# A change to a kernel

A Trainium2 kernel in raw Bass. Each change is traced through the code before it is run; then its result is given, and at the end why.

## The inputs

The reference program's inputs, by name, type and shape:

~~~text
x: float32 [3125, 64]
src: int32 [103125]
dst: int32 [103125]
edge_attr_64: float32 [103125, 64]
L0_gnn_enc_node_w: float32 [64, 64]
L0_gnn_enc_node_b: float32 [64]
L0_gnn_enc_edge_w: float32 [64, 64]
L0_gnn_enc_edge_b: float32 [64]
L0_gnn_ln_g: float32 [4, 64]
L0_gnn_ln_b: float32 [4, 64]
L0_gnn_mlp1_w: float32 [4, 64, 128]
L0_gnn_mlp1_b: float32 [4, 128]
L0_gnn_mlp_ln_g: float32 [4, 128]
L0_gnn_mlp_ln_b: float32 [4, 128]
L0_gnn_mlp2_w: float32 [4, 128, 64]
L0_gnn_mlp2_b: float32 [4, 64]
L0_gnn_t: float32 [4]
~~~

## The kernel

This version passes the check below. Parts that the changes do not touch are left out, as marked.

~~~python
import concourse.bass as bass
from concourse import mybir
from contextlib import ExitStack
P = 128
F = 64
HID = 128
LAYERS = 4
NODES = 3125
EDGES = 103125
NT = -(-NODES // P)
NP_ROWS = NT * P
HALVES = 2
CH = 1024
KT = CH // P
BANK = 512
SLOTS = 3
XS = 4
SQ = 32
NSQ = CH // SQ
FB = F // SQ
NSTORE = P // SQ
EA = -(-EDGES // HALVES)
EB = EDGES - EA
COLS = -(-EA // BANK) * BANK
NBLK = -(-COLS // CH)
TAIL = [512, 512, 256, 128, 128]
WIDTHS = [CH] * ((COLS - sum(TAIL)) // CH) + TAIL
STARTS = [sum(WIDTHS[:_c]) for _c in range(len(WIDTHS))]
NCH = len(WIDTHS)
ROWS = P // HALVES
RC = COLS // ROWS
SKIP = (COLS - EA) // P
BOUNDARY_ROW = NBLK * CH * HALVES
ZERO_ROW = BOUNDARY_ROW + 1
TABLE_ROWS = BOUNDARY_ROW + 2
EPS_MSG = 1e-7
LN_EPS = 1e-5
BIG = 1.5e38
FAR = 1 << 20
GROUPS = [(0, 4), (21, 4), (4, 4), (17, 4), (8, 3), (14, 3), (11, 3)]
NG = len(GROUPS)
TG = 4
H0_GROUPS = [(0, 7), (7, 7), (14, 7), (21, 4)]
KEY_SLOTS = 3
KEEP_CHUNKS = 2
KEEP_SLOTS = 2
NKEEP = (NCH - len(TAIL) + 1) // KEEP_CHUNKS + 1
GB = 5
PIECES_1H = NT // GB
SPLIT = 2
PARTS = [(0, SPLIT), (SPLIT, GB)]
HOT_SLOTS = 2
BIT_SLOTS = 3
WAITS_OF = [[g for g in range(NCH) if g % 2 == s] for s in range(2)]
STORES_PER_LAYER = [16 * NSTORE * len(w) for w in WAITS_OF]
STORES_PER_LAYER[1] += 16
LAST_FULL = NCH - len(TAIL) - 1
FIRST_CHOSEN = [c for c in range(NCH) if (c % 2 == 0 or c % 8 == 5) and 2 <= c <= 48]
CHOSEN = [0] + FIRST_CHOSEN
BUILD_SLOT = {0: 50}
BANKS = sorted(set(FIRST_CHOSEN + CHOSEN), key=lambda c: BUILD_SLOT.get(c, c))
BANK_SLOTS = [BUILD_SLOT.get(c, c) for c in BANKS]
NB1H = len(BANKS)
PART_SCALE = [2.0 ** 14, 2.0 ** 13, 2.0 ** 11, 2.0 ** 7, 2.0 ** -1]
BANK_COLS = HALVES * BANK
SUB = NB1H * BANK_COLS // P
assert ROWS * RC == COLS and sum(n for _, n in GROUPS) == NT and sum(n for _, n in H0_GROUPS) == NT
def width(c):
    return WIDTHS[c]
def tiles(c):
    return width(c) // P
def turned_by_pe(c):
    return c > LAST_FULL
def first_tile(c):
    return SKIP if c == 0 else 0
def chosen(layer):
    return FIRST_CHOSEN if layer == 0 else CHOSEN
def bank_of(c):
    return BANKS.index(c)
def bank_built_for(slot):
    return BANK_SLOTS.index(slot) if slot in BANK_SLOTS else None
def parts_built_in(c):
    built = [(bank_built_for(c + 2), 1), (bank_built_for(c + 3), 0)]
    if c == 0:
        built = [(bank_built_for(2), 0)] + built
    return [(n, part) for n, part in built if n is not None]
def pieces_before(layer, c):
    past = len(FIRST_CHOSEN) + (layer - 1) * len(CHOSEN) if layer > 0 else 0
    return GB * (past + sum(k < c for k in chosen(layer)))
def hot_slot(c):
    return CHOSEN.index(c) % HOT_SLOTS
def loads_before(layer, c):
    per_layer = sum(hot_slot(k) == hot_slot(c) for k in CHOSEN)
    return (layer - 1) * per_layer + CHOSEN.index(c) // HOT_SLOTS
def gathered_tiles(layer, c):
    return BANK // P if c in chosen(layer) else tiles(c)
def block_of(c):
    return STARTS[c] // CH, STARTS[c] % CH
def attr_place(c):
    blk, at = block_of(c)
    if width(c) == CH:
        return blk * P, 0, P
    return blk * P + at * HALVES // CH * F, at * HALVES % CH, F
def keep_block(c):
    return min(c // KEEP_CHUNKS, NKEEP - 1)
def keep_chunks(b):
    return range(b * KEEP_CHUNKS, (b + 1) * KEEP_CHUNKS if b < NKEEP - 1 else NCH)
GATHERS_UP_TO = []
for _g in range(LAYERS * NCH):
    _c = _g % NCH
    GATHERS_UP_TO.append((GATHERS_UP_TO[_g - SLOTS] if _g >= SLOTS else 0) + HALVES * (gathered_tiles(_g // NCH, _c) - first_tile(_c)))
assert sum(WIDTHS) == COLS and NCH % SLOTS == 0 and NCH % 2 == 0 and NT % GB == 0 and SUB * P == NB1H * BANK_COLS
assert all(tiles(c) == KT for c in BANKS) and min(BANK_SLOTS) >= 2 and SKIP < BANK // P
def gnn_kernel(nc, x_nodes, x_t, dst_stream, src_tiles, src_banks, attr_t, enc_node_w, enc_node_b, enc_edge_w, enc_edge_b,
               ln_g, ln_b, mlp1, mlp_ln_g, mlp_ln_b, mlp2_w, mlp2_b, t_in,
               z_table, rows_table, keep_dram, keys_dram, bits_dram, one_hot_dram, out):
    f32, i32, u8 = mybir.dt.float32, mybir.dt.int32, mybir.dt.uint8
    bf16, fp8 = mybir.dt.bfloat16, mybir.dt.float8e5
    ALU, ACT, AX = mybir.AluOpType, mybir.ActivationFunctionType, mybir.AxisListType
    dst_now = [dst_stream[h, 1:1 + COLS].rearrange("(r c) -> r c", c=RC) for h in range(HALVES)]
    dst_before = [dst_stream[h, 0:COLS].rearrange("(r c) -> r c", c=RC) for h in range(HALVES)]
    keep_stream = [keep_dram[h:h + 1, :] for h in range(HALVES)]
    z_rows = z_table.rearrange("(t p) f -> p t f", p=P)
    rows_by_chunk = rows_table[0:BOUNDARY_ROW, :].rearrange("(c b i h) (f e) -> c (h f) i b e", c=NBLK, i=SQ, h=HALVES, f=FB)
    def stored_rows(c, n, part):
        p0 = part * SQ
        row = STARTS[c] * HALVES
        return rows_table[row:row + n * P * HALVES, :].rearrange("(k p h) e -> p k (h e)", p=P, h=HALVES)[p0:p0 + SQ]
    with ExitStack() as ctx:
        def sb(name, shape, dt=f32):
            return ctx.enter_context(nc.sbuf_tensor(name, shape, dt))
        def slots(name, n, shape, dt=f32):
            return [sb(f"{name}{s}", shape, dt) for s in range(n)]
        def sem(name):
            return ctx.enter_context(nc.semaphore(name))
        def sems(name, n):
            return [sem(f"{name}{s}") for s in range(n)]
# ... lines 138 to 170 left out
        rows_all = sb("rows_all", [P, 2, NSQ, 2, SQ])
        rows = [rows_all[:, s] for s in range(2)]
        rows_by_tile = [rows_all[:, s].rearrange("p b q j -> p (b q j)").rearrange("p (k e) -> p k e", e=HALVES * 2 * F) for s in range(2)]
# ... lines 174 to 185 left out
        BW = BANK_COLS // 4
        HOT_WORDS = PIECES_1H * GB * BANK_COLS // 4
        N_SHARED, N_AGG, N_BITS = 4 * TG * HID + 4 * TG * F, NT * 2 * F, (PIECES_1H + 1) * BW
# ... lines 189 to 191 left out
        hot = [one_hot, between[:, 0:HOT_WORDS].bitcast(fp8).rearrange("p (k i c) -> p k i c", i=PIECES_1H, k=GB)]
        def carve(at, n, inner):
            return shared[:, at:at + TG * inner * n].rearrange("p (s t e) -> p s t e", s=n, e=inner)
        hid_all, nb_all = carve(0, 2, HID), carve(4 * TG * HID, 2, F)
# ... lines 196 to 254 left out
        X = [ctx.enter_context(nc.psum_tensor(f"X{s}", [P, CH], f32)) for s in range(XS)]
# ... lines 256 to 259 left out
        def ends_at(layer):
            return X[(layer + 1) * NCH % XS][0:1, :]
# ... lines 262 to 265 left out
        pool_set, ident_set, zero_stored = sem("pool_set"), sem("ident_set"), sem("zero_stored")
# ... lines 267 to 278 left out
        attr_landed, gathered, stored = sems("attr_landed", SLOTS), sems("gathered", SLOTS), sems("stored", 2)
        x_ready, msg_ready, tm_ready, pen_ready = sem("x_ready"), sem("msg_ready"), sem("tm_ready"), sem("pen_ready")
        first_max, run_max, last_max, shifted = sem("first_max"), sem("run_max"), sem("last_max"), sem("shifted")
        above_ready, exp_ready, below_ready, decay_ready = sem("above_ready"), sem("exp_ready"), sem("below_ready"), sem("decay_ready")
        weighted, den_ready, num_ready = sem("weighted"), sem("den_ready"), sem("num_ready")
        den_turned, rows_ready = sem("den_turned"), sem("rows_ready")
        pieces_turned, den_copied = sem("pieces_turned"), sem("den_copied")
# ... lines 286 to 296 left out
        N_X, N_DST, N_CONST, N_PARAM = 3, 6, 3, 7
        PREP_CHUNKS = range(1, 1 + NT)
        @block.sync
        def _(sp):
# ... lines 301 to 303 left out
            for h in range(HALVES):
                sp.dma_start(dnow[h * ROWS:(h + 1) * ROWS, :], dst_now[h]).then_inc(dst_landed, 16)
                sp.dma_start(dbef[h * ROWS:(h + 1) * ROWS, :], dst_before[h]).then_inc(dst_landed, 16)
                sp.dma_start(last_i[:, h:h + 1], dst_stream[h:h + 1, COLS:COLS + 1].broadcast_to([P, 1])).then_inc(dst_landed, 16)
            sp.dma_start(idx[:, :], src_tiles).then_inc(idx_landed, 16)
            sp.wait_ge(consts_set, 1)
# ... lines 310 to 312 left out
            def load_attr(g):
                if g >= SLOTS:
                    sp.wait_ge(attr_used, g - SLOTS + 1)
                c = g % NCH
                row, at, parts = attr_place(c)
                n = HALVES * min(width(c), BANK)
                sp.dma_start(attr[g % SLOTS][0:parts, 0:n], attr_t[row:row + parts, at:at + n])\
                    .then_inc(attr_landed[g % SLOTS], 16)
            def load_keep(k):
                layer, b = k // NKEEP, k % NKEEP
                if k >= KEEP_SLOTS:
                    layer_was, b_was = (k - KEEP_SLOTS) // NKEEP, (k - KEEP_SLOTS) % NKEEP
                    sp.wait_ge(pen_ready, layer_was * NCH + keep_chunks(b_was)[-1] + 1)
                at = STARTS[keep_chunks(b)[0]]
                n = sum(width(c) for c in keep_chunks(b))
                for h in range(HALVES):
                    sp.dma_start(keep8[k % KEEP_SLOTS][h * F:(h + 1) * F, 0:n],
                                 keep_stream[h][:, at:at + n].broadcast_to([F, n])).then_inc(keep_landed[k % KEEP_SLOTS], 16)
            def store_rows(layer, c, parts):
                g = layer * NCH + c
                blk, at = block_of(c)
                b0 = at // SQ
                n = NSQ - b0 if layer == 0 and c == NCH - 1 else width(c) // SQ
                sp.wait_ge(rows_ready, g + 1)
                if turned_by_pe(c):
                    k = n * SQ // P
                    for a in parts:
                        sp.dma_start(stored_rows(c, k, a), rows_by_tile[g % 2][a * SQ:(a + 1) * SQ, 0:k, :]).then_inc(stored[g % 2], 16)
                    return
                for a in parts:
                    sp.dma_start(rows_by_chunk[blk, a, :, b0:b0 + n, :],
                                 rows[g % 2][a * SQ:(a + 1) * SQ, 0:n].rearrange("i b q j -> i b (q j)")).then_inc(stored[g % 2], 16)
            def load_bits(n):
                if n == 0:
                    sp.wait_ge(bits_stored, 16)
                    sp.wait_ge(z_split, 1)
                if n >= BIT_SLOTS:
                    sp.wait_ge(narrowed, n - BIT_SLOTS + 1)
                sp.dma_start(bits_now[n % BIT_SLOTS].bitcast(u8).rearrange("p (r c) -> p r c", c=BANK_COLS),
                             bits_dram[:, n * BANK_COLS:(n + 1) * BANK_COLS].unsqueeze(0)
                             .broadcast_to([P, PIECES_1H + 1, BANK_COLS])).then_inc(bits_landed[n % BIT_SLOTS], 16)
            def store_part(n, part):
                a, b = PARTS[part]
                sp.wait_ge(built, n * GB + b)
                sp.dma_start(one_hot_dram[n * P:(n + 1) * P, a:b], one_hot[:, a:b]).then_inc(hot_stored[part], 16)
# ... lines 358 to 360 left out
            for h in range(HALVES):
                sp.dma_start(keep_stream[h][:, 0:COLS].rearrange("o (r c) -> (o r) c", c=RC),
                             keepc[h * ROWS:(h + 1) * ROWS, :]).then_inc(keep_stored, 16)
            for i, (t, n) in enumerate(H0_GROUPS):
# ... lines 365 to 388 left out
            sp.dma_start(lnb[:, :, :], ln_b.broadcast_to([P, LAYERS, F])).then_inc(params_landed, 16)
            sp.dma_start(rows_table[ZERO_ROW:ZERO_ROW + 1, :], zero_row[:, :]).then_inc(zero_stored, 16)
            loaded = 3
            for layer in range(LAYERS):
                for c in range(NCH):
                    g = layer * NCH + c
                    if c % KEEP_CHUNKS == 0 and c // KEEP_CHUNKS < NKEEP - 1 and layer * NKEEP + c // KEEP_CHUNKS >= 1:
                        load_keep(layer * NKEEP + c // KEEP_CHUNKS + KEEP_SLOTS - 1)
                    while loaded <= min(g + SLOTS + 2, (layer + 1) * NCH + SLOTS - 1, LAYERS * NCH - 1):
                        load_attr(loaded)
                        loaded += 1
                    if layer == 0:
                        for n, part in parts_built_in(c):
                            store_part(n, part)
                        n = bank_built_for(c + 2)
                        if n is not None and n + BIT_SLOTS < NB1H:
                            load_bits(n + BIT_SLOTS)
                    if layer == LAYERS - 1 and c == 0:
                        sp.wait_ge(built, NB1H * GB)
                        sp.dma_start(x_sb[:, :, :], x_nodes).then_inc(nodes_landed, 16)
                    store_rows(layer, c, range(NSTORE if c < NCH - 1 else NSTORE // 2))
                sp.wait_ge(ends_ready, layer + 1)
                sp.dma_start(rows_table[BOUNDARY_ROW:BOUNDARY_ROW + 1, :],
                             ends_row[:, :, :, :].rearrange("o f q j -> o (f q j)")).then_inc(stored[1], 16)
                if layer < LAYERS - 1:
                    load_keep((layer + 1) * NKEEP)
                    for i, (t, n) in enumerate(GROUPS):
                        if i < NG - 1:
                            sp.wait_ge(z_ready, layer * (NG - 1) + i + 1)
                        else:
                            sp.wait_ge(z_last, layer + 1)
                        sp.dma_start(z_rows[:, t:t + n, :], z_sb[:, t:t + n, :]).then_inc(z_stored, 16)
            out_rows = out[0:(NT - 1) * P, :].rearrange("(t p) f -> p t f", p=P)
            for i, (t, n) in enumerate(GROUPS):
                sp.wait_ge(fin_ready, i + 1)
                if t + n < NT:
                    sp.dma_start(out_rows[:, t:t + n, :], x_sb[:, t:t + n, :]).then_inc(out_stored, 16)
                else:
                    sp.dma_start(out_rows[:, t:t + n - 1, :], x_sb[:, t:t + n - 1, :]).then_inc(out_stored, 16)
                    sp.dma_start(out[(NT - 1) * P:NODES, :], x_sb[0:NODES - (NT - 1) * P, NT - 1, :]).then_inc(out_stored, 16)
            sp.wait_ge(out_stored, 16 * (NG + 1))
        @block.gpsimd
        def _(pool):
            nc.gpsimd.memset(ident[:, :], 0.0).then_inc(ident_set, 1)
            pool.wait_ge(ident_set, 1)
            nc.gpsimd.affine_select(out=ident[:, :], in_=ident[:, :], compare_op=ALU.not_equal, fill=1.0, base=0,
                                    pattern=[[-1, P]], channel_multiplier=1).then_inc(ident_set, 1)
            nc.gpsimd.iota(node_i[:, :], pattern=[[P, NT]], base=0, channel_multiplier=1).then_inc(pool_set, 1)
            nc.gpsimd.memset(gath[0][:, 0:SKIP * HALVES * F], 0.0).then_inc(pool_set, 1)
            pool.wait_ge(pool_set, 2)
            pool.wait_ge(ident_set, 2)
            def settle():
                pool.sem_inc(settled, 1)
            def gather_keys(i):
                if i == 0:
                    pool.wait_ge(rows_found, 1)
                    pool.wait_ge(keys_stored, 16)
                if i >= KEY_SLOTS:
                    pool.wait_ge(keys_counted, i - KEY_SLOTS + 1)
                settle()
                pool.indirect_dma_start(out=key_rows[i % KEY_SLOTS], out_offset=None, in_=keys_dram,
                                        in_offset=bass.IndirectOffsetOnAxis(ap=row_i[:, i:i + 1], axis=0))\
                    .then_inc(keys_gathered[i % KEY_SLOTS], 16)
            for layer in range(LAYERS):
                if layer == 0:
                    pool.wait_ge(idx_landed, 16)
                    pool.wait_ge(z_stored, 16 * len(H0_GROUPS))
                else:
                    pool.wait_ge(z_stored, 16 * (len(H0_GROUPS) + layer * NG))
                for c in range(NCH):
                    g = layer * NCH + c
                    s = g % SLOTS
                    if g >= SLOTS:
                        pool.wait_ge(x_ready, g - SLOTS + 1)
                    settle()
                    for n in range(first_tile(c) * HALVES, gathered_tiles(layer, c) * HALVES):
                        col = STARTS[c] // P * HALVES + n
                        pool.indirect_dma_start(out=gath[s][:, n * F:(n + 1) * F], out_offset=None, in_=z_table,
                                                in_offset=bass.IndirectOffsetOnAxis(ap=idx[:, col:col + 1], axis=0))\
                            .then_inc(gathered[s], 16)
                    if layer == 0 and c in PREP_CHUNKS:
                        gather_keys(c - PREP_CHUNKS[0])
                    if layer == 0 and c == PREP_CHUNKS[-1] + 5:
                        pool.wait_ge(col_ready, 1)
                        nc.gpsimd.tensor_reduce(out=tile_col[:, :], in_=col_f[:, :], axis=AX.C, op=ALU.max).then_inc(tile_col_ready, 1)
                if layer == 0:
                    pool.wait_ge(zero_stored, 16)
                    pool.wait_ge(pos_ready, 1)
                    pool.wait_ge(enough_ready, 1)
                    settle()
                    needed = [[pool.value_load(enough[0:1, s, i:i + 1], min_val=16 * NSTORE, max_val=STORES_PER_LAYER[s])
                               for s in range(2)] for i in range(NG)]
                def add_tiny(i):
                    t, n = GROUPS[i]
                    pool.wait_ge(agg_gathered[i], 16 * n * (layer + 1))
                    nc.gpsimd.tensor_scalar(agg_parts[:, t:t + n, :, 0, :], agg_parts[:, t:t + n, :, 0, :], 1e-16, None, ALU.add)\
                        .then_inc(nb_ready, 1)
                for i, (t0, n) in enumerate(GROUPS):
                    for s in range(2):
                        pool.wait_ge(stored[s], STORES_PER_LAYER[s] if layer == 0 else needed[i][s] + layer * STORES_PER_LAYER[s])
                    settle()
                    for t in range(t0, t0 + n):
                        pool.indirect_dma_start(out=agg[:, t, :], out_offset=None, in_=rows_table,
                                                in_offset=bass.IndirectOffsetOnAxis(ap=pos_i[:, t:t + 1], axis=0))\
                            .then_inc(agg_gathered[i], 16)
# ... lines 494 to 498 left out
                if layer < LAYERS - 1:
                    for i, (t, n) in enumerate(GROUPS[:-1]):
                        q = layer * NG + i
                        z = zn[q % 2][:, 0:n, :]
                        pool.wait_ge(zn_ready, layer * (NG - 1) + i + 1)
                        nc.gpsimd.tensor_tensor(z, z, lnb[:, layer:layer + 1, :].broadcast_to([P, n, F]), ALU.add)\
                            .then_inc(z_shifted, 1)
                        pool.wait_ge(z_shifted, layer * (NG - 1) + i + 1)
                        nc.gpsimd.tensor_scalar(z_sb[:, t:t + n, :], z, 0.0, None, ALU.max).then_inc(z_ready, 1)
            last = LAYERS - 1
            def shift_last(i):
                t, n = GROUPS[i]
                z = zn[(last * NG + i) % 2][:, 0:n, :]
                pool.wait_ge(zn_ready, last * (NG - 1) + i + 1)
                nc.gpsimd.tensor_tensor(z, z, lnb[:, last:last + 1, :].broadcast_to([P, n, F]), ALU.add).then_inc(z_shifted, 1)
            def centre_y(i):
                t, n = GROUPS[i]
                pool.wait_ge(mean3_ready, i + 1)
                nc.gpsimd.tensor_tensor(yn[i % 2][:, 0:n, :], zn[(last * NG + i) % 2][:, 0:n, :],
                                        mean3[i][:, 0:n].unsqueeze(2).broadcast_to([P, n, F]), ALU.subtract).then_inc(y_ready, 1)
            def scale_y(i):
                t, n = GROUPS[i]
                pool.wait_ge(rstd3_ready, i + 1)
                nc.gpsimd.tensor_tensor(x_sb[:, t:t + n, :], yn[i % 2][:, 0:n, :],
                                        rstd3[i][:, 0:n].unsqueeze(2).broadcast_to([P, n, F]), ALU.mult).then_inc(fin_ready, 1)
            for i in range(NG + 2):
                if 1 <= i <= NG:
                    if i >= 3:
                        pool.wait_ge(fin_ready, i - 2)
                    centre_y(i - 1)
                if i < NG:
# ... lines 530 to 533 left out
        def _(pe):
            pe.wait_ge(x_landed, 16 * N_X)
            pe.wait_ge(consts_set, 3)
            for i, (t0, n) in enumerate(H0_GROUPS):
                for t in range(t0, t0 + n):
                    last = nc.tensor.matmul(h0_bank[i][:, (t - t0) * F:(t - t0 + 1) * F], xT[:, t * P:(t + 1) * P],
                                            enc_node[:, :], start=True, stop=True)
                last.then_inc(h0_ready, 1)
            pe.wait_ge(diag_ready, 1)
            nc.tensor.matmul(conv_bank[0][:, 0:P], ones[:, :], diag[:, :], start=True, stop=True).then_inc(bounds_ready, 1)
            pe.wait_ge(consts_landed, 16 * N_CONST)
            pe.wait_ge(pool_set, 2)
            pe.wait_ge(h0_copied, len(H0_GROUPS))
            def edge_product(layer, c):
                g = layer * NCH + c
                s = g % SLOTS
                pe.wait_ge(attr_landed[s], 16 * (g // SLOTS + 1))
                if g >= XS:
                    pe.wait_ge(num_ready, g - XS + 1)
                if c >= XS and turned_by_pe(c - XS):
                    pe.wait_ge(rows_ready, g - XS + 1)
                w = min(width(c), BANK)
                for b in range(-(-width(c) // BANK)):
# ... lines 557 to 560 left out
            def add_by_one_hot(layer, c, part):
                x = X[(layer * NCH + c) % XS]
                if part == 0 and c == chosen(layer)[0]:
                    pe.wait_ge(z_split, layer + 1)
                if layer == 0:
                    bank = one_hot
                else:
                    bank = hot[hot_slot(c)]
                    pe.wait_ge(hot_landed[hot_slot(c)][part], 16 * (loads_before(layer, c) + 1))
                for k in range(*PARTS[part]):
                    if layer == 0:
                        pe.wait_ge(built, bank_of(c) * GB + k + 1)
                    for i in range(PIECES_1H):
                        for third in range(3):
                            for h in range(HALVES):
                                last = nc.tensor.matmul(x[h * F:(h + 1) * F, BANK:CH], z_parts[:, i * GB + k, third, :],
                                                        bank[:, k, i, h * BANK:(h + 1) * BANK], start=False,
                                                        stop=(k == GB - 1 and i == PIECES_1H - 1 and third == 2))
                    last.then_inc(used, 1)
            def add_rows(layer, c):
                g = layer * NCH + c
                s = g % SLOTS
                pe.wait_ge(gathered[s], 16 * GATHERS_UP_TO[g])
                for k in range(gathered_tiles(layer, c)):
                    last = nc.tensor.matmul(X[g % XS][:, k * P:(k + 1) * P], gath[s][:, k * P:(k + 1) * P], ident[:, :],
                                            is_transpose=True, start=False,
                                            stop=((k + 1) * P % BANK == 0 or k + 1 == tiles(c)))
                last.then_inc(x_ready, 1)
            def turn_rows(layer, c):
                g = layer * NCH + c
                for q, ready in enumerate((den_ready, num_ready)):
                    pe.wait_ge(ready, g + 1)
                    at = BANK if q == 0 else 0
                    for k in range(tiles(c)):
                        last = nc.tensor.transpose(X[g % XS][:, at + k * P:at + (k + 1) * P], state[g % 2][:, q, k * P:(k + 1) * P],
                                                   ident[:, :])
                    last.then_inc(pieces_turned, 1)
            def turn_z(q, i, n):
                if q >= 2:
                    pe.wait_ge(in_copied, q - 1)
                for k in range(n):
                    nc.tensor.matmul(in_bank[q % 2][0:F, k * P:(k + 1) * P], z_sb[:, GROUPS[i][0] + k, :], ident[:, :],
                                     is_transpose=True, start=k == 0, stop=False)
            def turn_in(q, n):
                pe.wait_ge(in_ready, q + 1)
                for k in range(n):
                    last = nc.tensor.matmul(in_bank[q % 2][0:F, k * P:(k + 1) * P], node_in[q % 2][:, k, :], ident[:, :],
                                            is_transpose=True, start=False, stop=k == n - 1)
                last.then_inc(in_t, 1)
            def hidden(q, i, n, layer):
                pe.wait_ge(in_copied, q + 1)
                if q >= 2:
                    pe.wait_ge(hid_ready, q - 1)
                for k in range(n):
                    last = nc.tensor.matmul(hid_bank[q % 2][:, k * HID:(k + 1) * HID], inT[q % 2][:, k * P:(k + 1) * P],
                                            w1[:, layer, :], start=True, stop=True)
                last.then_inc(hidden_ready, 1)
            def turn_hid(q, i, n):
                pe.wait_ge(hid_ready, q + 1)
                if q >= 2:
                    pe.wait_ge(hid_copied, q - 1)
                for k in range(n):
                    last = nc.tensor.transpose(turn_bank[q % 2][:, k * P:(k + 1) * P], hid[q % 2][:, k, :], ident[:, :])
                last.then_inc(hid_t, 1)
            def convolve(q, i, n, layer):
                pe.wait_ge(hid_copied, q + 1)
                if q >= 2:
                    pe.wait_ge(h_added, q - 1)
                for k in range(n):
                    last = nc.tensor.matmul(conv_bank[q % 2][:, k * F:(k + 1) * F], hidT[q % 2][:, k * P:(k + 1) * P],
                                            w2[:, layer, :], start=True, stop=True)
                last.then_inc(conv_ready, 1)
            for layer in range(LAYERS):
                if layer > 0:
                    pe.wait_ge(h_added, layer * NG)
                edge_product(layer, 0)
                edge_product(layer, 1)
                if 0 in chosen(layer):
                    add_by_one_hot(layer, 0, 0)
                    add_by_one_hot(layer, 0, 1)
                for c in range(NCH):
                    add_rows(layer, c)
                    if LAST_FULL + 3 <= c < NCH - 1:
                        turn_rows(layer, c - 2)
                    if layer > 0 and c + 1 in chosen(layer):
                        add_by_one_hot(layer, c + 1, 1)
                    if c + 2 < NCH - 1:
                        edge_product(layer, c + 2)
                    if c == NCH - 2:
                        edge_product(layer, NCH - 1)
                    if layer == 0 and c + 1 in chosen(layer):
                        add_by_one_hot(layer, c + 1, 1)
                    if c + 2 in chosen(layer):
                        add_by_one_hot(layer, c + 2, 0)
                g = layer * NCH + NCH - 1
                w = width(NCH - 1)
                turn_rows(layer, NCH - 3)
                pe.wait_ge(last_max, g + 1)
                pe.wait_ge(rows_ready, g - XS + 2)
                nc.tensor.matmul(ends_at(layer)[:, 0:P], top[g % 2][:, :], ident[:, :], start=True, stop=True).then_inc(ends_t, 1)
                turn_rows(layer, NCH - 2)
                turn_rows(layer, NCH - 1)
                for n in range(2):
                    last = nc.tensor.matmul(ends_at(layer)[:, (n + 1) * P:(n + 2) * P], state[g % 2][:, n, w - 1:w], ident[:, :],
                                            start=True, stop=True)
                last.then_inc(ends_t, 1)
                pe.wait_ge(ends_ready, layer + 1)
                pe.wait_ge(rows_ready, g + 1)
                if layer == 0:
                    pe.wait_ge(weights_ready, 1)
                for i in range(NG + 4):
                    q = layer * NG + i
                    if 3 <= i < NG + 3:
                        turn_hid(q - 3, i - 3, GROUPS[i - 3][1])
                    if 4 <= i:
                        convolve(q - 4, i - 4, GROUPS[i - 4][1], layer)
                    if i < NG:
                        turn_z(q, i, GROUPS[i][1])
                    if 1 <= i <= NG:
                        hidden(q - 1, i - 1, GROUPS[i - 1][1], layer)
                    if i < NG:
                        turn_in(q, GROUPS[i][1])
        @block.scalar
        def _(act):
            def penalties(layer, c):
                g = layer * NCH + c
                s = g % SLOTS
                w = width(c)
                b = keep_block(c)
                k, at = layer * NKEEP + b, STARTS[c] - STARTS[keep_chunks(b)[0]]
                act.wait_ge(keep_landed[k % KEEP_SLOTS], 16 * HALVES * (k // KEEP_SLOTS + 1))
                if g >= SLOTS:
                    act.wait_ge(num_ready, g - SLOTS + 1)
                nc.scalar.activation(decay[s][:, 0:w], keep8[k % KEEP_SLOTS][:, at:at + w], ACT.Copy,
                                     scale=BIG, bias=-BIG).then_inc(pen_ready, 1)
            def messages(layer, c):
                g = layer * NCH + c
                s = g % SLOTS
                w = width(c)
                act.wait_ge(x_ready, g + 1)
                if g >= SLOTS:
                    act.wait_ge(weighted, g - SLOTS + 1)
                nc.scalar.activation(msg[s][:, 0:w], X[g % XS][:, 0:w], ACT.Relu, bias=edge_bias[:, :]).then_inc(msg_ready, 1)
                act.wait_ge(msg_ready, g + 1)
                nc.scalar.activation(X[g % XS][:, 0:w], msg[s][:, 0:w], ACT.Copy, scale=tcol[:, layer:layer + 1])\
                    .then_inc(tm_ready, 1)
            def exponents(layer, c):
                g = layer * NCH + c
                s = g % SLOTS
                w = width(c)
                x, r = X[g % XS][:, 0:w], decay[s][:, 0:w]
                act.wait_ge(last_max, g + 1)
                act.wait_ge(shifted, g + 1)
                nc.scalar.activation(r, x, ACT.Relu).then_inc(above_ready, 1)
                nc.scalar.activation(x, x, ACT.Relu, scale=-1.0).then_inc(below_ready, 1)
                act.wait_ge(above_ready, g + 1)
                nc.scalar.activation(r, r, ACT.Exp, scale=-1.0).then_inc(decay_ready, 1)
                act.wait_ge(below_ready, g + 1)
                nc.scalar.activation(x, x, ACT.Exp, scale=-1.0).then_inc(exp_ready, 1)
            def copy_rows(layer, c):
                g = layer * NCH + c
                w, late = width(c), layer * (NCH - LAST_FULL - 1) + c - LAST_FULL
                if g >= 2:
                    act.wait_ge(stored[g % 2], STORES_PER_LAYER[g % 2] * layer + 16 * NSTORE * (c // 2))
                to = rows_all[:, g % 2].rearrange("p b q j -> p (b q j)")[:, 0:2 * w].rearrange("p (m q j) -> p m q j", q=2, j=SQ)
                act.wait_ge(pieces_turned, 2 * late - 1)
                nc.scalar.activation(to[:, :, 0, :], X[g % XS][:, BANK:BANK + w].rearrange("p (m j) -> p m j", j=SQ), ACT.Copy)\
                    .then_inc(den_copied, 1)
                act.wait_ge(pieces_turned, 2 * late)
                act.wait_ge(den_copied, late)
                nc.scalar.activation(to[:, :, 1, :], X[g % XS][:, 0:w].rearrange("p (m j) -> p m j", j=SQ), ACT.Copy)\
                    .then_inc(rows_ready, 1)
            def find_lanes(n):
                act.wait_ge(bits_landed[n % BIT_SLOTS], 16 * (n // BIT_SLOTS + 1))
                if n > 0:
                    act.wait_ge(spread, n)
                nc.scalar.activation(lane_miss, lane_bytes[n % BIT_SLOTS], ACT.Abs, bias=lane_off[:, :]).then_inc(off_lane, 1)
                act.wait_ge(off_lane, n + 1)
                if n > 1:
                    act.wait_ge(narrowed, n - 1)
                nc.scalar.activation(own_lane[n % 2].bitcast(u8), lane_miss, ACT.Relu, bias=all_bits[:, :], scale=-255.0).then_inc(spread, 1)
            def count_keys(i):
                if i == 0:
                    act.wait_ge(rows_found, 1)
                act.wait_ge(keys_gathered[i % KEY_SLOTS], 16 * (i // KEY_SLOTS + 1))
                if i > 0:
                    act.wait_ge(keys_counted, i)
                nc.scalar.activation(junk[:, :], key_rows[i % KEY_SLOTS], ACT.Sign, scale=-1.0, bias=query_under[:, i:i + 1],
                                     accum_out=cnt_eq[:, i:i + 1]).then_inc(counted_under, 1)
                act.wait_ge(counted_under, i + 1)
                nc.scalar.activation(junk[:, :], key_rows[i % KEY_SLOTS], ACT.Sign, scale=-1.0, bias=query_over[:, i:i + 1],
                                     accum_out=cnt_le[:, i:i + 1]).then_inc(keys_counted, 1)
            def load_part(layer, j, part):
                a, b = PARTS[part]
                if layer == 1:
                    act.wait_ge(hot_stored[part], 16 * NB1H)
                if j >= HOT_SLOTS:
                    act.wait_ge(used, pieces_before(layer, CHOSEN[j - HOT_SLOTS]) + b)
                else:
                    act.wait_ge(used, pieces_before(layer, 0))
                if j == 1:
                    act.wait_ge(z_split, layer + 1)
                n = bank_of(CHOSEN[j])
                act.dma_start(hot[j % HOT_SLOTS][:, a:b].bitcast(f32), one_hot_dram[n * P:(n + 1) * P, a:b].bitcast(f32))\
                    .then_inc(hot_landed[j % HOT_SLOTS][part], 16)
            def copy_in(q, n):
                act.wait_ge(in_t, q + 1)
                if q >= 2:
                    act.wait_ge(hidden_ready, q - 1)
                nc.scalar.activation(inT[q % 2][0:F, 0:n * P], in_bank[q % 2][0:F, 0:n * P], ACT.Copy).then_inc(in_copied, 1)
            def square_hidden(q, i, n):
                act.wait_ge(hidden_ready, q + 1)
                for k in range(n):
                    last = nc.scalar.activation(sq1[q % 2][:, k, :], hid_bank[q % 2][:, k * HID:(k + 1) * HID], ACT.Square,
                                                accum_out=var1[i][:, k:k + 1])
                last.then_inc(var1_ready, 1)
            def deviation(count, ready, var, sd, n, scale, done):
                act.wait_ge(ready, count)
                nc.scalar.activation(sd[:, 0:n], var[:, 0:n], ACT.Sqrt, bias=eps_col[:, :], scale=scale).then_inc(done, 1)
            def copy_hid(q, n, layer):
                act.wait_ge(hid_t, q + 1)
                if q >= 2:
                    act.wait_ge(conv_ready, q - 1)
                nc.scalar.activation(hidT[q % 2][:, 0:n * P], turn_bank[q % 2][:, 0:n * P], ACT.Relu,
                                     bias=b1c[:, layer:layer + 1], scale=g1c[:, layer:layer + 1]).then_inc(hid_copied, 1)
            def square_h(q, i, t, n):
                act.wait_ge(h_added, q + 1)
                for k in range(n):
                    last = nc.scalar.activation(sq2[q % 2][:, k, :], h_sb[:, t + k, :], ACT.Square, accum_out=var2[i][:, k:k + 1])
                last.then_inc(var2_ready, 1)
            def square_y(i, n):
                act.wait_ge(y_ready, i + 1)
                for k in range(n):
                    last = nc.scalar.activation(sq3[i % 2][:, k, :], yn[i % 2][:, k, :], ACT.Square, accum_out=var3[i][:, k:k + 1])
                last.then_inc(var3_ready, 1)
            for i, (t, n) in enumerate(H0_GROUPS):
                act.wait_ge(h0_ready, i + 1)
                nc.scalar.activation(z_sb[:, t:t + n, :], h0_bank[i][:, 0:n * F].rearrange("p (t f) -> p t f", f=F), ACT.Copy)\
                    .then_inc(h0_copied, 1)
            act.wait_ge(consts_landed, 16 * N_CONST)
            act.wait_ge(consts_set, 5)
            for layer in range(LAYERS):
                for c in range(NCH):
                    if c == 0:
                        penalties(layer, 0)
                        if layer == 0:
                            act.wait_ge(t_landed, 16)
                        else:
                            for part in range(len(PARTS)):
                                load_part(layer, 1, part)
                    messages(layer, c)
                    if turned_by_pe(c - 2):
                        copy_rows(layer, c - 2)
                    if layer > 0:
                        for part in range(len(PARTS)):
                            k = c if part == 1 or c == 0 else c + 1
                            if k in CHOSEN and CHOSEN.index(k) + HOT_SLOTS < len(CHOSEN):
                                load_part(layer, CHOSEN.index(k) + HOT_SLOTS, part)
                    n = bank_built_for(c + 3)
                    if layer == 0 and n is not None:
                        find_lanes(n)
                    exponents(layer, c)
                    if layer == 0 and c == 0:
                        find_lanes(bank_built_for(2))
                    if c < NCH - 1:
                        penalties(layer, c + 1)
                    if layer == 0 and c in PREP_CHUNKS:
                        count_keys(c - PREP_CHUNKS[0])
                act.wait_ge(ends_shifted, layer + 1)
                nc.scalar.activation(ends_exp[:, :], ends_shift[:, :], ACT.Exp).then_inc(ends_exped, 1)
                copy_rows(layer, NCH - 2)
                copy_rows(layer, NCH - 1)
                g, c = layer * NCH + NCH - 1, NCH - 1
                act.wait_ge(rows_ready, g + 1)
                blk, at = block_of(c)
                b0 = at // SQ
                n = NSQ - b0 if layer == 0 else width(c) // SQ
                k = n * SQ // P
                for a in range(NSTORE // 2, NSTORE):
                    act.dma_start(stored_rows(c, k, a), rows_by_tile[g % 2][a * SQ:(a + 1) * SQ, 0:k, :]).then_inc(stored[g % 2], 16)
                nc.scalar.activation(sd3[0][:, 0:1], eps_col[:, :], ACT.Sqrt)
                if layer < LAYERS - 1:
                    for part in range(len(PARTS)):
                        load_part(layer + 1, 0, part)
                if layer == 0:
                    act.wait_ge(params_landed, 16 * N_PARAM)
                final = layer == LAYERS - 1
                for i in range(NG + 8 if final else NG + 5):
                    q = layer * NG + i
                    if final and 8 <= i:
                        deviation(i - 7, var3_ready, var3[i - 8], sd3[i - 8], GROUPS[i - 8][1], 1.0 / F, sd3_ready)
                    if 2 <= i < NG + 2:
                        deviation(q - 1, var1_ready, var1[i - 2], sd1[i - 2], GROUPS[i - 2][1], 1.0 / HID, sd1_ready)
                    if 5 <= i < NG + 5:
                        square_h(q - 5, i - 5, *GROUPS[i - 5])
                    if 3 <= i < NG + 3:
                        copy_hid(q - 3, GROUPS[i - 3][1], layer)
                    if 5 <= i < NG + 5:
                        deviation(q - 4, var2_ready, var2[i - 5], sd2[i - 5], GROUPS[i - 5][1], 1.0 / F, sd2_ready)
                    if final and 7 <= i < NG + 7:
                        square_y(i - 7, GROUPS[i - 7][1])
                    if 1 <= i <= NG:
# ... lines 863 to 866 left out
        def _(dve):
            v = nc.vector
            class Steps:
                def __init__(self, s, n=0):
                    self.s, self.n = s, n
                def mark(self, ins):
                    self.n += 1
                    ins.then_inc(self.s, 1)
                def wait(self):
                    dve.wait_ge(self.s, self.n)
                def link(self, ins):
                    self.mark(ins)
                    self.wait()
# ... lines 880 to 923 left out
            def turn_state(layer, c, q, done):
                g = layer * NCH + c
                w = width(c)
                v.transpose(rows[g % 2][:, 0:w // SQ, q, :], state[g % 2][:, q, 0:w].rearrange("p (b j) -> p b j", j=SQ))\
                    .then_inc(done, 1)
# ... lines 929 to 958 left out
            def numerator_sums(layer, c):
# ... lines 960 to 962 left out
                if not turned_by_pe(c):
                    if g >= 2:
                        dve.wait_ge(stored[g % 2], STORES_PER_LAYER[g % 2] * layer + 16 * NSTORE * (c // 2))
                    turn_state(layer, c, 0, den_turned)
                dve.wait_ge(weighted, g + 1)
                if g >= 1:
                    dve.wait_ge(num_ready, g)
                v.tensor_tensor_scan(out=state[g % 2][:, 1, 0:w], data0=decay[s][:, 0:w], data1=X[g % XS][:, 0:w],
                                     initial=state[(g - 1) % 2][:, 1, before - 1:before], op0=ALU.mult, op1=ALU.add).then_inc(num_ready, 1)
                if not turned_by_pe(c):
                    dve.wait_ge(num_ready, g + 1)
                    dve.wait_ge(den_turned, layer * (LAST_FULL + 1) + c + 1)
                    turn_state(layer, c, 1, rows_ready)
            ns = Steps(node_step)
            def softmax_sums(layer, c):
                running_max(layer, c)
                if c == NCH - 1:
                    ends_maxima(layer)
                if c > 0:
                    numerator_sums(layer, c - 1)
                denominator_sums(layer, c)
                if c == NCH - 1:
                    numerator_sums(layer, c)
# ... lines 986 to 1099 left out
            def ends_maxima(layer):
                at = ends_at(layer)
                dve.wait_ge(ends_t, 2 * layer + 1)
                ns.mark(v.tensor_copy(ends[:, 0:F], at[:, 0:F]))
                ns.link(v.tensor_scalar(ends[:, F:P], at[:, F:P], pen_same[0:1, :], None, ALU.add))
                ns.link(v.tensor_tensor(ends_max[:, :], ends[:, 0:F], ends[:, F:P], ALU.max))
                ns.mark(v.tensor_tensor(ends_shift[:, 0:F], ends[:, 0:F], ends_max[:, :], ALU.subtract))
                v.tensor_tensor(ends_shift[:, F:P], ends[:, F:P], ends_max[:, :], ALU.subtract).then_inc(ends_shifted, 1)
            def merge_ends(layer):
                at = ends_at(layer)
                dve.wait_ge(ends_t, 2 * layer + 2)
                dve.wait_ge(ends_exped, layer + 1)
                ns.mark(v.tensor_tensor(ends_w[:, 0, :], at[:, P:2 * P], ends_exp[:, :], ALU.mult))
                ns.link(v.tensor_tensor(ends_w[:, 1, :], at[:, 2 * P:3 * P], ends_exp[:, :], ALU.mult))
                v.tensor_tensor(ends_row[:, :, :, :].rearrange("o f q j -> o q f j"),
                                ends_w[:, :, 0:F].rearrange("o q (f j) -> o q f j", f=FB),
                                ends_w[:, :, F:P].rearrange("o q (f j) -> o q f j", f=FB), ALU.add).then_inc(ends_ready, 1)
# ... lines 1117 to 1205 left out
def kernel(x, src, dst, edge_attr_64, L0_gnn_enc_node_w, L0_gnn_enc_node_b, L0_gnn_enc_edge_w, L0_gnn_enc_edge_b,
# ... lines 1207 to 1211 left out
    def arr(a):
        return np.asarray(a)
# ... lines 1214 to 1216 left out
    def streams(a, front):
        s = np.zeros((HALVES, front + COLS) + a.shape[1:], a.dtype)
        s[0, front + COLS - EA:] = a[:EA]
        s[1, front + COLS - EB:] = a[EA:][::-1]
        return s
    def chunked(a):
        s = np.zeros((HALVES, NBLK * CH) + a.shape[2:], a.dtype)
        s[:, :COLS] = a
        return s.reshape((HALVES, NBLK) + ((CH,) if a.ndim > 2 else (KT, P)) + a.shape[2:])
# ... lines 1226 to 1234 left out
        row, at, parts = attr_place(c)
# ... lines 1236 to 1264 left out
    args = [nc.dram_tensor(k, a.shape, mybir.dt.from_np(a.dtype), kind="ExternalInput").ap() for k, a in arrays.items()]
    f32 = mybir.dt.float32
    args.append(nc.dram_tensor("z_table", (NP_ROWS, F), f32).ap())
    args.append(nc.dram_tensor("rows_table", (TABLE_ROWS, 2 * F), f32).ap())
    args.append(nc.dram_tensor("keep_dram", (HALVES, COLS), mybir.dt.uint8).ap())
    args.append(nc.dram_tensor("keys_dram", (P, RC), f32).ap())
    args.append(nc.dram_tensor("bits_dram", (PIECES_1H + 1, NB1H * BANK_COLS), mybir.dt.uint8).ap())
    args.append(nc.dram_tensor("one_hot_dram", (NB1H * P, GB, PIECES_1H, BANK_COLS), mybir.dt.float8e5).ap())
    args.append(nc.dram_tensor("y_out", (NODES, F), f32, kind="ExternalOutput").ap())
# ... lines 1274 to 1277 left out
~~~

## The check

Each version is built for the chip and then run in the instruction-level simulator with its race detector on. The run must end, and the outputs must be finite and agree with the reference within bounds. A version can fail by a data race, a semaphore race, a deadlock, NaN or inf, wrong values, a read of memory that it has not written, or a refusal by the build. The simulator fills memory that was never written with NaN and refuses most reads of bytes that still belong to an earlier tile.

## Change 1, to the kernel above

~~~diff
--- before.py
+++ after.py
@@ -55,7 +55,7 @@
 STORES_PER_LAYER = [16 * NSTORE * len(w) for w in WAITS_OF]
 STORES_PER_LAYER[1] += 16
 LAST_FULL = NCH - len(TAIL) - 1
-FIRST_CHOSEN = [c for c in range(NCH) if (c % 2 == 0 or c % 8 == 5) and 2 <= c <= 48]
+FIRST_CHOSEN = list(range(2, 49, 2))
 CHOSEN = [0] + FIRST_CHOSEN
 BUILD_SLOT = {0: 50}
 BANKS = sorted(set(FIRST_CHOSEN + CHOSEN), key=lambda c: BUILD_SLOT.get(c, c))
@@ -71,6 +71,8 @@
     return width(c) // P
 def turned_by_pe(c):
     return c > LAST_FULL
+def row_place(c):
+    return 1024 if c > LAST_FULL + 2 and c < NCH - 1 else 0
 def first_tile(c):
     return SKIP if c == 0 else 0
 def chosen(layer):
@@ -335,9 +337,9 @@
                 n = NSQ - b0 if layer == 0 and c == NCH - 1 else width(c) // SQ
                 sp.wait_ge(rows_ready, g + 1)
                 if turned_by_pe(c):
-                    k = n * SQ // P
+                    k, k0 = n * SQ // P, row_place(c) // (HALVES * 2 * F)
                     for a in parts:
-                        sp.dma_start(stored_rows(c, k, a), rows_by_tile[g % 2][a * SQ:(a + 1) * SQ, 0:k, :]).then_inc(stored[g % 2], 16)
+                        sp.dma_start(stored_rows(c, k, a), rows_by_tile[g % 2][a * SQ:(a + 1) * SQ, k0:k0 + k, :]).then_inc(stored[g % 2], 16)
                     return
                 for a in parts:
                     sp.dma_start(rows_by_chunk[blk, a, :, b0:b0 + n, :],
@@ -640,7 +642,7 @@
                     add_by_one_hot(layer, 0, 1)
                 for c in range(NCH):
                     add_rows(layer, c)
-                    if LAST_FULL + 3 <= c < NCH - 1:
+                    if c == LAST_FULL + 3:
                         turn_rows(layer, c - 2)
                     if layer > 0 and c + 1 in chosen(layer):
                         add_by_one_hot(layer, c + 1, 1)
@@ -654,16 +656,18 @@
                         add_by_one_hot(layer, c + 2, 0)
                 g = layer * NCH + NCH - 1
                 w = width(NCH - 1)
-                turn_rows(layer, NCH - 3)
+                turn_rows(layer, NCH - 4)
                 pe.wait_ge(last_max, g + 1)
                 pe.wait_ge(rows_ready, g - XS + 2)
                 nc.tensor.matmul(ends_at(layer)[:, 0:P], top[g % 2][:, :], ident[:, :], start=True, stop=True).then_inc(ends_t, 1)
+                turn_rows(layer, NCH - 3)
                 turn_rows(layer, NCH - 2)
-                turn_rows(layer, NCH - 1)
+                pe.wait_ge(num_ready, g + 1)
                 for n in range(2):
                     last = nc.tensor.matmul(ends_at(layer)[:, (n + 1) * P:(n + 2) * P], state[g % 2][:, n, w - 1:w], ident[:, :],
                                             start=True, stop=True)
                 last.then_inc(ends_t, 1)
+                turn_rows(layer, NCH - 1)
                 pe.wait_ge(ends_ready, layer + 1)
                 pe.wait_ge(rows_ready, g + 1)
                 if layer == 0:
@@ -720,9 +724,9 @@
             def copy_rows(layer, c):
                 g = layer * NCH + c
                 w, late = width(c), layer * (NCH - LAST_FULL - 1) + c - LAST_FULL
-                if g >= 2:
-                    act.wait_ge(stored[g % 2], STORES_PER_LAYER[g % 2] * layer + 16 * NSTORE * (c // 2))
-                to = rows_all[:, g % 2].rearrange("p b q j -> p (b q j)")[:, 0:2 * w].rearrange("p (m q j) -> p m q j", q=2, j=SQ)
+                act.wait_ge(stored[g % 2], STORES_PER_LAYER[g % 2] * layer + 16 * NSTORE * (c // 2 - (c > LAST_FULL + 2)))
+                at = row_place(c)
+                to = rows_all[:, g % 2].rearrange("p b q j -> p (b q j)")[:, at:at + 2 * w].rearrange("p (m q j) -> p m q j", q=2, j=SQ)
                 act.wait_ge(pieces_turned, 2 * late - 1)
                 nc.scalar.activation(to[:, :, 0, :], X[g % XS][:, BANK:BANK + w].rearrange("p (m j) -> p m j", j=SQ), ACT.Copy)\
                     .then_inc(den_copied, 1)
@@ -809,8 +813,8 @@
                             for part in range(len(PARTS)):
                                 load_part(layer, 1, part)
                     messages(layer, c)
-                    if turned_by_pe(c - 2):
-                        copy_rows(layer, c - 2)
+                    if turned_by_pe(c - 3):
+                        copy_rows(layer, c - 3)
                     if layer > 0:
                         for part in range(len(PARTS)):
                             k = c if part == 1 or c == 0 else c + 1
@@ -826,8 +830,10 @@
                         penalties(layer, c + 1)
                     if layer == 0 and c in PREP_CHUNKS:
                         count_keys(c - PREP_CHUNKS[0])
+                copy_rows(layer, NCH - 4)
                 act.wait_ge(ends_shifted, layer + 1)
                 nc.scalar.activation(ends_exp[:, :], ends_shift[:, :], ACT.Exp).then_inc(ends_exped, 1)
+                copy_rows(layer, NCH - 3)
                 copy_rows(layer, NCH - 2)
                 copy_rows(layer, NCH - 1)
                 g, c = layer * NCH + NCH - 1, NCH - 1
~~~

### Trace

1. The diff, in order.
 - `FIRST_CHOSEN` becomes the even numbers 2..48. `CHOSEN`, `BANKS`, `NB1H`, `SUB`, `GATHERS_UP_TO` and the bank counts follow.
 - New `row_place(c)` gives an offset inside a `rows_all` slot.
 - `store_rows` reads tiles `k0:k0 + k` and increments `stored`.
 - The in-loop `turn_rows` on the tensor queue runs for one c only.
 - The tail of that queue is reordered: `turn_rows(NCH - 4)`, ends, `NCH - 3`, `NCH - 2`, a `num_ready` wait, ends, `NCH - 1`.
 - `copy_rows` loses its `g >= 2` guard, waits for a smaller `stored` count in some chunks, and writes at `row_place`.
 - The scalar loop copies `c - 3` in place of `c - 2`.
 - After that loop, `copy_rows(NCH - 4)` and `copy_rows(NCH - 3)` are added.

2. Constants. EA = 51563 and COLS = 101 * 512 = 51712. The tail sums to 1536, so there are 49 full chunks. NCH = 54 and LAST_FULL = 48. The tail is chunks 49 (512), 50 (512), 51 (256), 52 (128) and 53 (128). 54 is even, so g % 2 = c % 2.

3. Does the shorter `FIRST_CHOSEN` break a count? It has 24 entries, `CHOSEN` has 25, NB1H = 25 and SUB = 200, so the assert holds. Bank slots are 2, 4, .., 48, 50, with bank 0 last. `parts_built_in(0)` gives bank 0 parts 0 and 1. At c = 1 it gives part 0 of bank 1, and at c = 2 part 1. The scalar side calls `find_lanes(0)` at c = 0 and `find_lanes(1)` at c = 1, one call per bank. `loads_before` uses 13 and 12 per slot, computed from `CHOSEN`. Chunks 5, 13, .. now gather all eight tiles, and `GATHERS_UP_TO` and `add_rows` both use `gathered_tiles`. `find_bits`, `build_part` and the host arrays are partly left out. No fault appears in the printed lines.

4. Do the new row places overlap? A slot holds 2048 floats per partition. Slot 1: chunk 49 takes 0:1024, 51 takes 1024:1536, 53 takes 0:256. Slot 0: chunk 50 takes 0:1024, 52 takes 1024:1280. On the store side, k0 = 1024 // 256 = 4, so chunk 51 reads tiles 4:6, which is 1024:1536, as written. In layer 0 chunk 53 stores k = 5 tiles, 0:1280. All of it was written earlier by chunk 53, by 49 and by 51. The places agree.

5. The tensor queue. c == 51 turns 49; after the loop it turns 50, 51, 52, 53, each once. Each `turn_rows` adds 2 to `pieces_turned`. `copy_rows(50)` has late = 2 and needs 3 and 4; `copy_rows(51)` needs 5 and 6. Does it deadlock? At c == 52 `edge_product(53)` needs `rows_ready` of 50 in layer 0, chunk 49's copy. The scalar queue makes that copy at c = 52 after `messages(52)`, whose x_ready comes from `add_rows(52)`, issued before that `edge_product`. Turn 50 needs `num_ready` of chunk 50, which `softmax_sums(51)` gives. No cycle is seen.

6. The scalar queue, run by hand from `if turned_by_pe(c - 3): copy_rows(layer, c - 3)`. c = 51 tests 48: no. c = 52 copies 49. c = 53 copies 50. After the loop comes `copy_rows(layer, NCH - 4)`, and NCH - 4 = 50. Chunk 50 is therefore copied twice. Then 51, 52 and 53 follow once each. Nothing guards the c = 53 trip, since `turned_by_pe(50)` is 50 > 48.

7. Is the second copy of 50 ordered against the store of 50? Its waits are `stored[0]` at 16 * 4 * 25 = 1600 in layer 0, `pieces_turned` at 3 and 4, and `den_copied` at 2. All were met at the first copy. 1600 covers chunks 0..48 only. After the first copy `rows_ready` reaches 51, and the sync queue issues the four stores of `rows_by_tile[0][.., 0:4, :]`. The second copy writes the same 1024 floats per partition with no wait for those DMAs. Between the copies stand `exponents(53)`, whose waits are `last_max` and `shifted`, and its activations. None of these concerns `stored`. This is an unordered write against a DMA read of SBUF.

8. The PSUM side. Chunk 50 in layer 0 lives in X[50 % 4] = X[2], and `ends_at(0)` is X[54 % 4] = X[2]. The tensor queue waits `rows_ready` at g - XS + 2 = 51, which the first copy meets, and `last_max` 54. It then writes `ends_at(layer)[:, 0:P]`. The second copy reads `X[2][:, 0:512]`, the same bank and quadrant. Nothing orders the two: `last_max` precedes both, and the copy does not wait on `ends_t`. The Trainium skill's PSUM page says that two engines on one bank and quadrant at once raise a collision, and that the chip does not arbitrate.

9. The count after it. The second copy adds 1 more to `rows_ready`, giving 52 while chunk 51 is still uncopied. `store_rows(51)` waits for exactly 52, so its DMAs may read 1024:1536 of slot 1 while `copy_rows(51)` writes it. That is another unordered pair. From there every count is one ahead, and `den_copied` is too. In layer 1 the DVE-turned chunks' stores pass one chunk early as well.

10. The shortened `stored` wait at 53: 16 * 4 * (26 - 1) = 1600 asks for chunks 1..49 in slot 1. Chunk 51's stores increment the same `stored[1]` and may be in flight beside 49's, because `copy_rows(51)` waits only through 47. The Trainium skill's DMA page says completion is not in order per issuing engine, and that two in-flight DMAs sharing a semaphore can fill one another's count. So 51's increments could meet a wait meant for 49's. This is a separate weakness, reached after the second copy of 50. At c = 49, 24 earlier chunks match 24; chunk 52 asks 1600, already met at chunk 50.

11. The moved ends matmuls: `num_ready` at g + 1 is waited for before `state` is read. The region `ends_at` at P:3P is free once chunk 50 is copied, save for the second copy of step 8, whose read of X[2][:, 0:512] also spans it.

12. Weighing. The double copy of chunk 50 occurs in layer 0 on every schedule, and its SBUF write is never ordered with the stores of chunk 50. The X[2] read and the early store of chunk 51 follow from the same line. The semaphore mixing of step 10 comes later. No hang is found. The expected first failure is a data race around the second `copy_rows(layer, NCH - 4)`.

Verdict before the run: it fails with a data race (chance of passing: 3 in 100).

### Result

The version failed with a data race.

~~~text
RaceCondition: Single-core race (core 0)
WRITE(rows_all) without proper synchronization with prior op READ(rows_all) that updates stored0 to 1616, but this WRITE only waited on stored0 >= 1600. The prior op is SDMA packets on HWDGE queue of SP (qSPDynamicHW) engines 0,1,2,3,4,5,6,7,8,9,10,11,12,13,14,15 (#414 on engine 0).
Prior Instruction I-679 :  SP DMACopy wait:S[rows_ready]>=51 out=[dt.float32@rows_table_set+12976128:[[256, 32], [32768, 4], [1, 256]]] in=[dt.float32@rows_all_set:[[4096, 32], [256, 4], [1, 256]]] queue=qSPDynamicHW mode=Copy oob_is_err=True cce_op=AluOpType.bypass single_packet=False ant_dge_precooked=True  update:S[stored0]+=16
Current Instruction I-30657 : ACT Activation wait:S[pieces_turned]>=3 out=[dt.float32@rows_all_set:[[4096, 128], [64, 16], [1, 32]]] in=[dt.float32@X2_set+512:[[1024, 128], [1, 512]], 0, 1, 0] func=ActivationFunctionType.Copy  update:S[den_copied]++1
~~~

## Trying a fix

Steps 6 and 7 found it: I-30657 is the second `copy_rows(layer, NCH - 4)`, waiting `stored0` 1600; I-679, waiting `rows_ready` 51, is chunk 50's first store, reaching 1616. One copy must go. Step 10's mixed `stored[1]` count, a separate slip, is mended too.

~~~diff
--- before.py
+++ after.py
@@ -725,5 +725,5 @@
                 g = layer * NCH + c
                 w, late = width(c), layer * (NCH - LAST_FULL - 1) + c - LAST_FULL
-                act.wait_ge(stored[g % 2], STORES_PER_LAYER[g % 2] * layer + 16 * NSTORE * (c // 2 - (c > LAST_FULL + 2)))
+                act.wait_ge(stored[g % 2], STORES_PER_LAYER[g % 2] * layer + 16 * NSTORE * (c // 2 - (row_place(c) > 0)))
                 at = row_place(c)
                 to = rows_all[:, g % 2].rearrange("p b q j -> p (b q j)")[:, at:at + 2 * w].rearrange("p (m q j) -> p m q j", q=2, j=SQ)
@@ -831,5 +831,4 @@
                     if layer == 0 and c in PREP_CHUNKS:
                         count_keys(c - PREP_CHUNKS[0])
-                copy_rows(layer, NCH - 4)
                 act.wait_ge(ends_shifted, layer + 1)
                 nc.scalar.activation(ends_exp[:, :], ends_shift[:, :], ACT.Exp).then_inc(ends_exped, 1)
~~~

Chunk 50 is copied once, at c = 53, so `rows_ready` and `den_copied` stay in step. Chunk 53 now waits for 1664, which includes chunks 49 and 51; chunks 51 and 52 keep their early waits at disjoint places. Chunk 51's stores do not depend on copy 53, so no cycle appears. The remaining risk is the left-out waits of the vector queue and the counts in `needed`, which may meet stores now in flight together. Chance of passing: 77 in 100.

The patched version passed the check.

The run confirms that chunk 50's second copy was the reported fault: without it the check passes, though the patched version was not run on a chip. The first hunk, never tested alone, gives up the change's shorter wait at chunk 53, whose copy again waits for chunk 51's stores. The forecast's worry over `needed` and the vector queue's waits rests on left-out lines; this run showed no fault there. It does not settle the point for other inputs, since `needed` is loaded at run time: if after layer 0 a count there can end with chunk 49 or 50, the stores of chunk 51 or 52, which may run beside them, could still fill it.

## Why change 1 failed

The deciding rule comes from the Trainium skill's DMA page: a DMA's semaphore shows that its data has moved only at the full completion count, so a wait on that semaphore that stops short of a store's own increments does not by itself order a write after it. Before the change each late chunk was copied once, behind the stores of the chunk that last used its slot.

A chip could be harmed too. The second copy mostly writes the same values again, but the ends matmuls may by then have replaced part of partition 0 of `X[2]`, or may collide with its read, so wrong values could land under the store. With `rows_ready` one ahead, later rows could also be stored before they are copied.

The trace in hindsight. Steps 6 and 7 decided it, and their conclusion holds. The list of waits in step 7 is incomplete: `exponents` also waits for `above_ready` and `below_ready`, which the scalar queue raises itself, so the second copy is still unordered. Where step 7 says chunks 0..48, the count takes in the even ones.

Steps 8 and 9 were not reached, since the simulator stopped first; both follow from the same extra call and leave with it.

The weakness in step 10 was not reached either, but it is real by the rule for counted waits: chunk 51's increments were ordered neither after the wait of chunk 53 nor after chunk 49's increments. In the patched version that wait counts chunk 51's stores as well, 16 * 4 * 26 = 1664 in layer 0.

Steps 3 and 5 lean partly on left-out lines; the patched version showed no hang or wrong value in the simulator.

To carry over. When a pipelined call is moved to a later trip and its tail calls are listed by hand, write out which chunk every loop trip and tail call handles, and check that each appears once and that its slot wait covers every store already released that reads the bytes it writes.
